# A change to a kernel

A Trainium2 kernel in raw Bass. Each change is traced through the code before it is run; then its result is given, and at the end why.

## The inputs

From the reference program:

~~~python
kernel_name = 'mk_gnn_preln_d4_gnn_r32_3507f9'
~~~

The reference program's inputs, by name, type and shape:

~~~text
x: float32 [3125, 256]
src: int32 [50000]
dst: int32 [50000]
edge_weight: float32 [50000]
edge_weight_n2: float32 [50000]
L0_gnn_W1: float32 [256, 512]
L0_gnn_b1: float32 [512]
L0_gnn_g1: float32 [512]
L0_gnn_bt1: float32 [512]
L0_gnn_W2: float32 [512, 256]
L0_gnn_b2: float32 [256]
L0_gnn_g2: float32 [256]
L0_gnn_bt2: float32 [256]
L0_gnn_eps_gin: float32 []
L1_gnn_gamma: float32 [256]
L1_gnn_beta: float32 [256]
L1_gnn_W_in: float32 [256, 256]
L1_gnn_b_in: float32 [256]
L1_gnn_W_out: float32 [256, 256]
L1_gnn_b_out: float32 [256]
L1_gnn_W_x2i: float32 [512, 512]
L1_gnn_b_x2i: float32 [512]
L1_gnn_W_h2h: float32 [256, 512]
L2_gnn_eps: float32 [1]
L2_gnn_W1: float32 [256, 256]
L2_gnn_b1: float32 [256]
L2_gnn_g1: float32 [256]
L2_gnn_be1: float32 [256]
L2_gnn_W2: float32 [256, 256]
L2_gnn_b2: float32 [256]
L2_gnn_g2: float32 [256]
L2_gnn_be2: float32 [256]
L3_gnn_W1: float32 [512, 512]
L3_gnn_b1: float32 [512]
L3_gnn_W2: float32 [512, 256]
L3_gnn_b2: float32 [256]
~~~

## The kernel

This version passes the check below. Parts that the changes do not touch are left out, as marked.

~~~python
import concourse.bass as bass
from concourse import mybir
from contextlib import ExitStack
P = 128
N = 3125
D = 256
E = 50000
EP = 125
EC = E // EP
NB = -(-N // P)
LAST = N - (NB - 1) * P
NP = NB * P
SP_IT = 5
CH_IT = 2 * SP_IT
ITERS = -(-(E + NB * (P - 1)) // (P * CH_IT))
CHUNKS = ITERS * CH_IT
SB = 5
assert CH_IT % SB == 0 and EP * EC == E
LEAD = 2
HID = 512
W = 448
NT = -(-N // W)
LN_EPS = 1e-5
SC = 10
SIT = EC // (2 * SC)
NORM_AT = 4
SPLIT = 5
RING = 5
PIT = SIT - NORM_AT
ROUNDS = EC // (PIT * RING)
COLS = ROUNDS * RING
FIELDS = 7
PARTS = FIELDS - 2
assert PIT * COLS == EC
MID = N // 2
PFS = 3
GROUP = 5
def rows(t):
    return LAST if t == NB - 1 else P
def width(n):
    return min(W, N - n * W)
def cols(n):
    return slice(n * W, n * W + width(n))
def gnn_kernel(nc, a, out):
    f32, bf16, f16, i32 = mybir.dt.float32, mybir.dt.bfloat16, mybir.dt.float16, mybir.dt.int32
    ALU, ACT, AX = mybir.AluOpType, mybir.ActivationFunctionType, mybir.AxisListType
    ds = bass.ds
    table = nc.dram_tensor("table", [N, D], f32).ap()
    qtable = nc.dram_tensor("qtable", [N, HID], f32).ap()
    xpark = nc.dram_tensor("xpark", [N, D], f32).ap()
    degrow = nc.dram_tensor("degrow", [1, N], f32).ap()
    recs_dram = [nc.dram_tensor(f"recs_{k}", [P * CHUNKS, 4], f32).ap() for k in range(SPLIT)]
    ctx = ExitStack()
    with ctx:
        def sb(name, shape, dt):
            return ctx.enter_context(nc.sbuf_tensor(name, shape, dt))
        def sem(name):
            return ctx.enter_context(nc.semaphore(name))
        def sems(name, n):
            return [sem(f"{name}{k}") for k in range(n)]
        x = sb("x", [P, NB * D], f32)
        xt = x[:, :].rearrange("p (t f) -> p t f", t=NB)
        TTm = sb("TT", [P, 2 * N], f32)
        TT = TTm[:, :].rearrange("p (k n) -> p k n", k=2)
        acc = sb("acc", [P, 2 * 3 * NP], f32)
        sums = [acc[:, o * 3 * NP:(o + 1) * 3 * NP].rearrange("p (k n) -> p k n", k=3) for o in range(2)]
        Hm = sb("H", [P, 4 * NP + 260], f32)
        H = Hm[:, 0:4 * NP].rearrange("p (k n) -> p k n", k=4)
        Tm = Hm[:, 0:NB * D].rearrange("p (t f) -> p t f", t=NB)
# ... lines 70 to 76 left out
        W1e = Hm[:, w0:w0 + 2048].rearrange("p (k n) -> p k n", k=4)
        recs = [sb(f"rec{o}", [P, CHUNKS, 4], f32) for o in range(2)]
        Wm = sb("Wm", [P, 2048], f32)
        W1a = Wm[:, 0:1024].rearrange("p (k n) -> p k n", k=2)
        W2a = Wm[:, 1024:2048].rearrange("p (k n) -> p k n", k=4)
        W1c = Wm[:, 0:512].rearrange("p (k n) -> p k n", k=2)
        W2c = Wm[:, 512:1024].rearrange("p (k n) -> p k n", k=2)
        W2e = Wm[:, 1024:2048].rearrange("p (k n) -> p k n", k=4)
        b1bc = Wm[:, 0:HID]
        oh = sb("oh", [P, CH_IT, P], f32)
        iota1 = sb("iota1", [P, P], f32)
        ident = sb("ident", [P, P], f32)
        identb = sb("identb", [P, P], bf16)
        ones = sb("ones", [P, P], f32)
        stg_idx = sb("stg_idx", [P, CH_IT], i32)
        stg_lw = sb("stg_lw", [P, CH_IT, 3], f32)
        blk_tabs = sb("blk_tabs", [64, CHUNKS], i32)
        blk_tab = [blk_tabs[32 * o:32 * o + 1, :] for o in range(2)]
        vec = sb("vec", [P, 48], f32)
        lnst = sb("lnst", [P, GROUP, 6], f32)
        lnmv = sb("lnmv", [P, NB, 2], f32)
        lnr = sb("lnr", [P, NB], f32)
        lnb = sb("lnb", [P, NB], f32)
        bst = sb("bst", [P, 4, NT, 6], f32)
        bmv = sb("bmv", [P, 4, 2], f32)
        bA = sb("bA", [P, 4], f32)
        bC = sb("bC", [P, 4], f32)
        epst = sb("epst", [P, 1], f32)
        mask = acc[0:EP, 0:NB * EC // 2].bitcast(bf16).rearrange("p (b c) -> p b c", b=NB)
        run0 = NB * EC // 2
        run = acc[0:EP, run0:run0 + NB * EC].rearrange("p (b c) -> p b c", b=NB)
        key_i = [Hm[0:EP, 0:EC].bitcast(i32), Hm[0:EP, EC:2 * EC].bitcast(i32)]
        wts = [Hm[0:EP, 2 * EC:3 * EC], Hm[0:EP, 3 * EC:4 * EC]]
        ti = Hm[0:EP, 4 * EC:5 * EC].bitcast(i32)
# ... lines 111 to 151 left out
        AB, GT = quad[0:2], quad[2:4]
        U = sums[0]
        PT = acc[:, 0:NB * 3 * HID // 2].bitcast(bf16).rearrange("p (b r f) -> p b r f", b=NB, r=3)
# ... lines 155 to 158 left out
        QS = 5
# ... lines 160 to 162 left out
        deg = TT[:, 0, :]
        rdeg = TT[:, 1, :]
# ... lines 165 to 173 left out
        NVEC = len(VCOL) + 2
        def v(name, k=None):
            o, n = VCOL[name]
            return vec[:, o:o + n] if k is None else vec[:, o + k:o + k + 1]
        ps = [ctx.enter_context(nc.psum_tensor(f"ps{b}", [P, 512], f32)) for b in range(8)]
        flip_bank = ps[SB + 2][:, 0:P].bitcast(bf16).rearrange("p (c n) -> p c n", n=P)
        def spread_bank(c):
            return ps[SB + c % 2][:, :]
        def sum_bank(c):
            return ps[c % SB][:, :]
        CONSTS = 13
        edges_loaded = sem("edges_loaded")
# ... lines 186 to 212 left out
        bn_var = sem("bn_var")
        bn_std = sem("bn_std")
        bn_ready = sem("bn_ready")
        act_ready = sem("act_ready")
        staged = sem("staged")
        landed = sems("landed", SP_IT)
        hot = sem("hot")
        summed = sem("summed")
        added = sem("added")
        sums_clear = sem("sums_clear")
        last_clear = sem("last_clear")
        z_ready = sem("z_ready")
        scaled = sem("scaled")
        u_ready = sem("u_ready")
        deg_stored = sem("deg_stored")
        deg_loaded = sem("deg_loaded")
        parked = sem("parked")
        unparked = sem("unparked")
        q_stored = sems("q_stored", QS)
        wdiff = sem("wdiff")
        p_sum = sem("p_sum")
        p_hi = sem("p_hi")
        p_ready = sem("p_ready")
        flipped = sem("flipped")
        flip_copied = sem("flip_copied")
        spread = sem("spread")
        joined = sem("joined")
        relued = sem("relued")
        out_stored = sem("out_stored")
        fills = [0] * 8
        jobs = {}
        def plan(stage, count, banks=range(8)):
            banks = list(banks)
            jobs[stage] = []
            for k in range(count):
                b = banks[k % len(banks)]
                fills[b] += 1
                jobs[stage].append((b, fills[b]))
        TG = [(g, min(4, NB - 4 * g)) for g in range(-(-NB // 4))]
        for o in range(2):
            plan(f"count{o}", 1, [6 + o])
        plan("T0", 2 * len(TG), range(PARTS, 8))
        plan("up0", 4 * NT)
        plan("down0", 2 * NT)
        plan("back0", NB)
        plan("T1", 2 * len(TG))
        jobs["ab1"], jobs["gates1"] = [], []
        banks = iter(range(16 * NT))
        def plan_more(stage):
            for _ in range(4):
                b = next(banks) % 8
                fills[b] += 1
                jobs[stage].append((b, fills[b]))
        plan_more("ab1")
        for n in range(NT):
            if n + 1 < NT:
                plan_more("ab1")
            plan_more("gates1")
        plan("back1", NB)
        plan("T2", 2 * len(TG))
        plan("up2", 2 * NT)
        plan("down2", 2 * NT)
        plan("back2", NB)
        plan("T3", 2 * len(TG))
        plan("q3", NB)
        plan("p3", NB)
        plan("down3", 2 * NT)
        plan("back3", NB)
        def wait_filled(eng, stage, k):
            b, c = jobs[stage][k]
            eng.wait_ge(filled[b], c)
            return ps[b]
        def wait_emptied(eng, stage, k):
            b, c = jobs[stage][k]
            eng.wait_ge(emptied[b], c)
        def bank(stage, k):
            return jobs[stage][k][0]
        def block_starts(eng, o, row, first, count):
            at = row * CH_IT + first
            return nc.values_load_multi_w_load_instructions(
                blk_tab[o][:, ds(at, count)], engines=[eng], min_val=0, max_val=(NB - 1) * P,
                skip_runtime_bounds_check_because="a count of blocks times their nodes")[1]
        def iterations(eng, n, body, between=None):
            with eng.Fori(n * ITERS, (n + 1) * ITERS - 1) as i:
                body(i, False)
            if between is not None:
                between()
            body((n + 1) * ITERS - 1, True)
        def ahead(i, j, d, last):
            if j + d < SP_IT:
                return i, j + d
            return None if last else (i + 1, j + d - SP_IT)
        PASSES = [(0, None, 0), (0, 1, 0), (1, 2, 1), (1, 1, 0), (0, None, 0)]
        ORDER = ["count1", "count0", "T0", "up0", "down0", "back0", "T1", "ab1", "gates1", "back1", "T2", "up2",
                 "down2", "back2", "T3", "q3", "p3", "down3", "back3"]
        block = ctx.enter_context(nc.Block())
        @block.sync
        def _(sp):
            def edge_view(name):
                return a[name].rearrange("(p c) -> p c", p=EP)
            sp.dma_start(key_i[0], edge_view("dst")).then_inc(edges_loaded, 16)
            sp.dma_start(key_i[1], edge_view("src")).then_inc(edges_loaded, 16)
# ... lines 315 to 317 left out
            def tiles(dram):
                return (dram[0:nfull * P, :].rearrange("(t p) f -> p t f", p=P), dram[nfull * P:N, :])
            main, tail = tiles(a["x"])
            sp.dma_start(xt[:, 0:nfull, :], main).then_inc(x_loaded, 16)
# ... lines 322 to 325 left out
            sp.dma_start(vec[:, eps_col[0]:eps_col[0] + 1],
                         a["L0_gnn_eps_gin"].to_broadcast([P, 1])).then_inc(vec_loaded, 16)
            sp.dma_start(vec[:, eps_col[2]:eps_col[2] + 1],
                         a["L2_gnn_eps"].to_broadcast([P, 1])).then_inc(vec_loaded, 16)
            def weight(dst, name, s):
                sp.dma_start(dst, a[name].rearrange("(k p) n -> p k n", p=P)).then_inc(s, 16)
# ... lines 332 to 336 left out
            def store_table(layer):
                for gidx in range(NB // GROUP):
                    sp.wait_ge(normed, layer * NB + (gidx + 1) * GROUP)
                    t0, t1 = gidx * GROUP, (gidx + 1) * GROUP
                    full = min(t1, nfull)
                    sp.dma_start(table[t0 * P:full * P, :].rearrange("(t p) f -> p t f", p=P),
                                 Tm[:, t0:full, :]).then_inc(tab_written, 16)
                sp.dma_start(table[nfull * P:N, :], Tm[0:LAST, nfull, :]).then_inc(tab_written, 16)
            store_table(0)
            for k in range(SPLIT):
                sp.wait_ge(sc_done[k], 16 * (EC // SPLIT))
                sp.dma_start(recs[1][:, :, :] if k == 0 else part[k - 1],
                             recs_dram[k].rearrange("(p c) r -> p c r", p=P)).then_inc(rec_loaded, 16)
            sp.wait_ge(added, CHUNKS + SB)
            sp.dma_start(degrow, sums[0][0:1, 2, 0:N]).then_inc(deg_stored, 16)
            b, c = jobs["down0"][-1]
            sp.wait_ge(filled[b], c)
            weight(W1c, "L2_gnn_W1", w_loaded[2])
            weight(W2c, "L2_gnn_W2", w_loaded[2])
            weight(W2e, "L3_gnn_W2", w_loaded[3])
            weight(Win, "L1_gnn_W_in", w_loaded[1])
            weight(Wout, "L1_gnn_W_out", w_loaded[1])
            weight(Wx2i, "L1_gnn_W_x2i", w_loaded[1])
            weight(Wh2h, "L1_gnn_W_h2h", w_loaded[1])
            store_table(1)
            store_table(2)
            b, c = jobs["gates1"][-1]
            sp.wait_ge(filled[b], c)
            weight(W1e, "L3_gnn_W1", w_loaded[3])
            b, c = jobs["down2"][-1]
            sp.wait_ge(filled[b], c)
            sp.dma_start(b1bc, a["L3_gnn_b1"].rearrange("(o n) -> o n", o=1).to_broadcast([P, HID])).then_inc(b1_loaded, 16)
            sp.wait_ge(normed, 4 * NB)
            main, tail = tiles(xpark)
            sp.dma_start(main, xt[:, 0:nfull, :]).then_inc(parked, 16)
            sp.dma_start(tail, xt[0:LAST, nfull, :]).then_inc(parked, 16)
            for t in range(NB):
                wait_emptied(sp, "q3", t)
                sp.dma_start(qtable[t * P:t * P + rows(t), :], qst[0:rows(t), t % QS, :]).then_inc(q_stored[t % QS], 16)
            b, c = jobs["p3"][-1]
            sp.wait_ge(filled[b], c)
            sp.wait_ge(deg_stored, 16)
            sp.dma_start(deg, degrow.to_broadcast([P, N])).then_inc(deg_loaded, 16)
            sp.wait_ge(parked, 32)
            sp.wait_ge(summed, 5 * CHUNKS + CH_IT)
            sp.dma_start(xt[:, 0:nfull, :], main).then_inc(unparked, 16)
            sp.dma_start(xt[0:LAST, nfull, :], tail).then_inc(unparked, 16)
            for gidx in range(NB // GROUP):
                for t in range(gidx * GROUP, (gidx + 1) * GROUP):
                    wait_emptied(sp, "back3", t)
                t0, t1 = gidx * GROUP, (gidx + 1) * GROUP
                full = min(t1, nfull)
                sp.dma_start(out[t0 * P:full * P, :].rearrange("(t p) f -> p t f", p=P),
                             xt[:, t0:full, :]).then_inc(out_stored, 16)
            sp.dma_start(out[nfull * P:N, :], xt[0:LAST, nfull, :]).then_inc(out_stored, 16)
            sp.wait_ge(out_stored, 16 * (NB // GROUP + 1))
        @block.gpsimd
        def _(pool):
            nc.gpsimd.memset(zeros, 0.0).then_inc(consts, 1)
# ... lines 396 to 416 left out
            def scatter_stage(i):
                for q in range(2):
                    pool.wait_ge(sc_staged[q], i + 1)
                    pool.sem_inc(stages_begun, 1)
                    for k in range(SC):
                        s = q * SC + k
                        if not isinstance(i, int) or s >= SPLIT:
                            pool.wait_ge(sc_done[k % SPLIT], 16 * (2 * q + k // SPLIT) + i * (32 * SC // SPLIT))
                            pool.sem_inc(stages_begun, 1)
                        pool.indirect_dma_start(
                            out=recs_dram[k % SPLIT],
                            out_offset=bass.IndirectOffsetOnAxis(ap=sst_idx[:, s:s + 1], axis=0),
                            in_=sst_rec[:, s, :], in_offset=None).then_inc(sc_done[k % SPLIT], 16)
            def gathers(n, src, dst):
                with pool.Fori(n * ITERS, (n + 1) * ITERS) as i:
                    for j in range(SP_IT):
                        pool.wait_ge(staged, i * SP_IT + j + 1)
                        pool.sem_inc(stages_begun, 1)
                        for c in (2 * j, 2 * j + 1):
                            pool.indirect_dma_start(
                                out=dst[:, c, :], out_offset=None, in_=src,
                                in_offset=bass.IndirectOffsetOnAxis(ap=stg_idx[:, c:c + 1], axis=0)
                            ).then_inc(landed[j], 16)
            def table_ready(layer):
                pool.wait_ge(tab_written, 16 * (NB // GROUP + 1) * (layer + 1))
            def clear(which):
                nc.gpsimd.memset(acc[:, which * 3 * NP:(which + 1) * 3 * NP], 0.0).then_inc(sums_clear, 1)
            def all_filled(st):
                b, c = jobs[st][-1]
                pool.wait_ge(filled[b], c)
# ... lines 447 to 455 left out
            for k in range(SPLIT - 1):
                nc.gpsimd.tensor_tensor(recs[1][:, :, :], recs[1][:, :, :], part[k], ALU.add).then_inc(merged, 1)
                pool.wait_ge(merged, k + 1)
            clear(1)
            all_filled("back0")
            pool.wait_ge(deg_stored, 16)
            clear(0)
            table_ready(1)
# ... lines 464 to 476 left out
        def _(act):
            def stage_half(i, q):
                uses = 2 * SC // SPLIT
                if not isinstance(i, int):
                    for k in range(SPLIT):
                        act.wait_ge(sc_done[k], i * (16 * uses) + (0 if q else -8 * uses))
                c0 = i * (2 * SC) + q * SC
                nc.scalar.copy(sst_idx[:, q * SC:(q + 1) * SC], slot[:, ds(c0, SC)])
                nc.scalar.copy(sst_rec[:, q * SC:(q + 1) * SC, :], erec[:, ds(c0, SC), :]).then_inc(sc_staged[q], 1)
            def stage_scatter(first, end):
                with act.Fori(first, end) as i:
                    for q in range(2):
                        stage_half(i, q)
            def weigh(n, m, c):
                act.wait_ge(lo_made, n + 1)
                for k in range(1, 4):
                    last = nc.scalar.activation(val_ring[:, c, k, :], lo_ring[:, c, :], ACT.Copy,
                                                scale=held[:, m, c, 3 + k:4 + k])
                last.then_inc(weighed, 1)
            def deviations(n, t0, m):
                act.wait_ge(ln_ready, n)
                nc.scalar.activation(lnr[:, t0:t0 + m], lnmv[:, t0:t0 + m, 1], ACT.Sqrt,
                                     bias=epst[:, 0:1], scale=1.0).then_inc(std_ready, 1)
            def norm_blocks(n, t0, m):
                act.wait_ge(ln_ready, n)
                for t in range(t0, t0 + m):
                    r = rows(t)
                    nc.scalar.activation(Tm[0:r, t, :], xt[0:r, t, :], ACT.Relu, bias=lnb[0:r, t:t + 1],
                                         scale=lnr[0:r, t:t + 1]).then_inc(normed, 1)
            def norm_rows(layer):
                for g in range(NB // GROUP):
                    n = (layer - 1) * (NB // GROUP) + g + 1
                    deviations(2 * n + 1, g * GROUP, GROUP)
                    norm_blocks(2 * n + 2, g * GROUP, GROUP)
            def take_transposes(layer):
                st = f"T{layer}"
                for g in range(len(TG)):
                    src = wait_filled(act, st, 2 * g)
                    n = min(512, N - 512 * g)
                    nc.scalar.copy(TT[:, 0, 512 * g:512 * g + n], src[:, 0:n]).then_inc(emptied[bank(st, 2 * g)], 1)
            def stage_pair(i, n, j):
                act.wait_ge(summed, i * CH_IT + 2 * j + 2)
                c0 = (i - n * ITERS) * CH_IT + 2 * j
                o = PASSES[n][0]
                nc.scalar.copy(stg_lw[:, 2 * j:2 * j + 2, :], recs[o][:, ds(c0, 2), 1:4])
                nc.scalar.copy(stg_idx[:, 2 * j:2 * j + 2], recs[o][:, ds(c0, 2), 0]).then_inc(staged, 1)
            def stage_pass(n):
                if PASSES[n][0] == 1:
                    act.wait_ge(merged, SPLIT - 1)
                with act.Fori(n * ITERS, (n + 1) * ITERS) as i:
                    for j in range(SP_IT):
                        stage_pair(i, n, j)
            def take_products(st, bias, dst, nf):
                for n in range(NT):
                    for f in range(nf):
                        src = wait_filled(act, st, n * nf + f)
                        nc.scalar.activation(dst[:, f, cols(n)], src[:, 0:width(n)], ACT.Identity, bias=v(bias, f),
                                             scale=1.0).then_inc(emptied[bank(st, n * nf + f)], 1)
            def bn_deviation(k, nf):
                act.wait_ge(bn_var, k)
                nc.scalar.activation(bA[:, 0:nf], bmv[:, 0:nf, 1], ACT.Sqrt, bias=epst[:, 0:1],
                                     scale=1.0).then_inc(bn_std, 1)
                act.wait_ge(bn_ready, k)
            def scale_tiles(dst, nf, func):
                for n in range(NT):
                    for f in range(nf):
                        nc.scalar.activation(dst[:, f, cols(n)], dst[:, f, cols(n)], func, bias=bC[:, f:f + 1],
                                             scale=bA[:, f:f + 1]).then_inc(act_ready, 1)
            act.sem_inc(flip_copied, 1)
            act.wait_ge(order_ready, 1)
# ... lines 547 to 579 left out
            for n in range(NT):
                if n >= 2:
                    act.wait_ge(u_ready, n - 1)
                for f in range(4):
                    src = wait_filled(act, "gates1", n * 4 + f)
# ... lines 585 to 598 left out
            for t in range(NB):
                src = wait_filled(act, "q3", t)
                if t >= QS:
                    act.wait_ge(q_stored[t % QS], 16 * (t // QS))
                nc.scalar.copy(qst[0:rows(t), t % QS, :], src[0:rows(t), :]).then_inc(
                    emptied[bank("q3", t)], 1)
            def p_part(t, part3):
                nc.scalar.copy(PT[0:rows(t), t, part3, :], pf[t % PFS][0:rows(t), :]).then_inc(p_hi, 1)
            for t in range(NB + 1):
                if t < NB:
# ... lines 609 to 615 left out
            def flips(i, j):
                l = i - 4 * ITERS
                act.wait_ge(flipped, l * SP_IT + j + 1)
                act.wait_ge(spread, l * CH_IT + 2 * j + 2)
                nc.scalar.copy(ohT[:, 2 * j:2 * j + 2, :], flip_bank).then_inc(flip_copied, 1)
            def relus(i, j):
                for c in (2 * j, 2 * j + 1):
                    act.wait_ge(joined, (i - 4 * ITERS) * CH_IT + c + 3)
                    nc.scalar.activation(hbuf[:, c, :], hbuf[:, c, :], ACT.Relu).then_inc(relued, 1)
# ... lines 625 to 628 left out
            relus(4 * ITERS, 0)
            def body4(i, last):
                for j in range(SP_IT):
                    for d, do in ((4, lambda i, j: stage_pair(i, 4, j)), (2, flips), (1, relus)):
                        if (nxt := ahead(i, j, d, last)) is not None:
                            do(*nxt)
            iterations(act, 4, body4)
        @block.vector
        def _(dve):
            nstep = [0]
            def link(ins):
                nstep[0] += 1
                ins.then_inc(vstep, 1)
                dve.wait_ge(vstep, nstep[0])
            V = nc.vector
            def sort(o):
# ... lines 645 to 670 left out
                V.tensor_tensor(tot[0:EP, 1:NB], ends[0:EP, 1:NB], ends[0:EP, 0:NB - 1],
                                ALU.subtract).then_inc(totals_ready, 1)
                cnt = wait_filled(dve, f"count{o}", 0)
                link(V.tensor_scalar(srti[:, :], cnt[:, 32:32 + NB], float(P - 1), None, ALU.add))
                link(V.tensor_scalar(srti[:, :], srti[:, :], 7, 7, ALU.arith_shift_right, ALU.logical_shift_left))
# ... lines 676 to 678 left out
                link(V.tensor_tensor(off[e], bend[e], padded[e], ALU.subtract))
                V.tensor_tensor(off[e], off[e], cnt[e, 0:NB], ALU.add).then_inc(emptied[bank(f"count{o}", 0)], 1)
                wait_emptied(dve, f"count{o}", 0)
                link(V.tensor_tensor(off[e], off[e], ends[e], ALU.subtract))
                link(V.scalar_tensor_tensor(off[e], off[e], -1.0, tot[e], ALU.add, ALU.add))
# ... lines 684 to 699 left out
                dve.wait_ge(order_ready, 2 - o)
            def ln_stats(g, back=None):
                stats = []
                for t in range(g * GROUP, (g + 1) * GROUP + 2):
                    if back is not None and t < (g + 1) * GROUP:
                        add_back(back, t)
                    if g * GROUP <= t - 1 < (g + 1) * GROUP:
                        r = rows(t - 1)
                        if back is not None:
                            wait_emptied(dve, back, t - 1)
                        V.bn_stats(lnst[0:r, (t - 1) % GROUP, :], xt[0:r, t - 1, :]).then_inc(vstep, 1)
                        nstep[0] += 1
# ... lines 712 to 717 left out
            def ln_scale(n, sl):
                dve.wait_ge(std_ready, n)
                dve.wait_ge(ln_ready, 2 * n - 1)
                link(V.reciprocal(lnr[:, sl], lnr[:, sl]))
                V.scalar_tensor_tensor(lnb[:, sl], lnmv[:, sl, 0], -1.0, lnr[:, sl], ALU.mult,
                                       ALU.mult).then_inc(ln_ready, 1)
            def layer_norm(layer, back):
                for g in range(NB // GROUP):
                    ln_stats(g, back).then_inc(ln_ready, 1)
                    ln_scale((layer - 1) * (NB // GROUP) + g + 2, slice(g * GROUP, (g + 1) * GROUP))
            def add_back(st, t):
                r = rows(t)
                src = wait_filled(dve, st, t)
                V.tensor_tensor(xt[0:r, t, :], xt[0:r, t, :], src[0:r, 0:D], ALU.add).then_inc(
                    emptied[bank(st, t)], 1)
            def take_transposes(layer):
                st = f"T{layer}"
                for g in range(len(TG)):
                    src = wait_filled(dve, st, 2 * g + 1)
                    n = min(512, N - 512 * g)
                    V.tensor_copy(TT[:, 1, 512 * g:512 * g + n], src[:, 0:n]).then_inc(emptied[bank(st, 2 * g + 1)], 1)
                wait_emptied(dve, st, 2 * len(TG) - 2)
                wait_emptied(dve, st, 2 * len(TG) - 1)
            def make_hot(i, j, wcol):
                dve.wait_ge(staged, i * SP_IT + j + 1)
                for c in (2 * j, 2 * j + 1):
                    if wcol is None:
                        last = V.tensor_scalar(oh[:, c, :], iota1[:, :], stg_lw[:, c, 0:1], None, ALU.is_equal)
                    else:
                        last = V.tensor_scalar(oh[:, c, :], iota1[:, :], stg_lw[:, c, 0:1], stg_lw[:, c, wcol:wcol + 1],
                                               ALU.is_equal, ALU.mult)
                last.then_inc(hot, 1)
            def add_chunk(i, c, dst, block0, slots):
                dve.wait_ge(summed, i * CH_IT + c + 1 + CH_IT)
                dve.wait_ge(added, i * CH_IT + c + SB)
                at = dst[:, 0:slots, ds(block0, P)]
                src = sum_bank(c)[:, 0:slots * P].rearrange("p (k n) -> p k n", k=slots)
                V.tensor_tensor(at, at, src, ALU.add).then_inc(added, 1)
            def sum_pass(n):
                o, wcol, d = PASSES[n]
                def body(i, last):
                    first = block_starts(mybir.EngineType.DVE, o, i - n * ITERS, 0, CH_IT)
                    for j in range(SP_IT):
                        if (nxt := ahead(i, j, LEAD, last)) is not None:
                            make_hot(*nxt, wcol)
                        for c in (2 * j, 2 * j + 1):
                            add_chunk(i, c, sums[d], first[c], 3)
                for j in range(LEAD):
                    make_hot(n * ITERS, j, wcol)
                iterations(dve, n, body)
                dve.wait_ge(added, (n + 1) * CHUNKS + SB)
            def gin_input(col):
                for n in range(NT):
                    for k in range(2):
                        V.scalar_tensor_tensor(sums[0][:, k, cols(n)], TT[:, k, cols(n)], vec[:, col:col + 1],
                                               sums[0][:, k, cols(n)], ALU.mult, ALU.add).then_inc(z_ready, 1)
            def bn_scale(k, nf, gamma, beta):
                for f in range(nf):
                    last = V.bn_aggr(bmv[:, f, :], bst[:, f, :, :].rearrange("p n s -> p (n s)"))
                last.then_inc(bn_var, 1)
                dve.wait_ge(bn_std, k)
                dve.wait_ge(bn_var, k)
                link(V.reciprocal(bA[:, 0:nf], bA[:, 0:nf]))
                link(V.tensor_tensor(bA[:, 0:nf], bA[:, 0:nf], v(gamma), ALU.mult))
                link(V.tensor_tensor(bC[:, 0:nf], bmv[:, 0:nf, 0], bA[:, 0:nf], ALU.mult))
                V.tensor_tensor(bC[:, 0:nf], v(beta), bC[:, 0:nf], ALU.subtract).then_inc(bn_ready, 1)
            def stats_of(st, src, nf):
                last = None
                for n in range(NT):
                    for f in range(nf):
                        wait_emptied(dve, st, n * nf + f)
                        last = V.bn_stats(bst[:, f, n, :], src[:, f, cols(n)])
                link(last)
            def place_edges():
# ... lines 792 to 806 left out
            def take_order():
                dve.wait_ge(placed, 1)
                p = [ps[k][:, 0:CHUNKS] for k in range(PARTS)]
                V.tensor_scalar(recs[0][:, :, 0], p[0], float(MID), None, ALU.add)
                V.tensor_copy(recs[0][:, :, 1], p[1])
                link(V.tensor_copy(recs[0][:, :, 2], p[2]))
                link(V.tensor_tensor(recs[0][:, :, 2], recs[0][:, :, 2], p[3], ALU.add))
                V.tensor_tensor(recs[0][:, :, 2], recs[0][:, :, 2], p[4], ALU.add).then_inc(rec0_ready, 1)
            dve.sem_inc(added, SB)
            dve.sem_inc(joined, 2)
# ... lines 817 to 827 left out
            ln_scale(1, slice(0, NB))
            V.memset(recs[0][:, :, 3], 0.0)
            place_edges()
            take_order()
            dve.wait_ge(vec_loaded, 16 * NVEC)
            V.tensor_scalar(vec[:, eps_col[0]:eps_col[0] + 1], vec[:, eps_col[0]:eps_col[0] + 1], 1.0, None, ALU.add)
            link(V.tensor_scalar(vec[:, eps_col[2]:eps_col[2] + 1], vec[:, eps_col[2]:eps_col[2] + 1], 1.0, None,
                                 ALU.add))
            dve.wait_ge(sc_staged[1], SIT)
            take_transposes(0)
            dve.wait_ge(sums_clear, 1)
            for k in range(SPLIT):
                dve.wait_ge(sc_done[k], 16 * (EC // SPLIT))
            sum_pass(0)
            gin_input(eps_col[0])
            stats_of("up0", H, 4)
            bn_scale(1, 4, "L0_gnn_g1", "L0_gnn_bt1")
            for n in range(NT):
                for f in range(2):
                    k = n * 2 + f
                    src = wait_filled(dve, "down0", k)
                    V.scalar_tensor_tensor(U[:, f, cols(n)], src[:, 0:width(n)], v("L0_gnn_b2", f), TT[:, f, cols(n)],
                                           ALU.add, ALU.add).then_inc(emptied[bank("down0", k)], 1)
            stats_of("down0", U, 2)
            bn_scale(2, 2, "L0_gnn_g2", "L0_gnn_bt2")
            layer_norm(1, "back0")
            take_transposes(1)
            for n in range(NT):
                for f in range(2):
                    last = V.bn_stats(bst[:, f, n, :], TT[:, f, cols(n)])
            link(last)
            bn_scale(3, 2, "L1_gnn_gamma", "L1_gnn_beta")
# ... lines 860 to 862 left out
            def finish(n):
                w, q = width(n), n % 2
                wait_emptied(dve, "gates1", 4 * n + 3)
                t = AB[q][:, 0:2, 0:w]
                link(V.tensor_tensor(t, TT[:, :, cols(n)], GT[q][:, 2:4, 0:w], ALU.subtract))
                link(V.tensor_tensor(t, t, GT[q][:, 0:2, 0:w], ALU.mult))
                V.tensor_tensor(U[:, 0:2, cols(n)], t, GT[q][:, 2:4, 0:w], ALU.add).then_inc(u_ready, 1)
            def linear_in(n):
                if n >= 2:
                    dve.wait_ge(u_ready, n - 1)
                for q in range(2):
                    for f in range(2):
                        src = wait_filled(dve, "ab1", 4 * n + 2 * q + f)
                        V.scalar_tensor_tensor(AB[n % 2][:, 2 * q + f, 0:width(n)], sums[q][:, 2, cols(n)],
                                               v("L1_gnn_b_out" if q else "L1_gnn_b_in", f), src[:, 0:width(n)],
                                               ALU.mult, ALU.add).then_inc(emptied[bank("ab1", 4 * n + 2 * q + f)], 1)
            def shift(n):
                for q in range(2):
                    for k in range(2):
                        if n == 0:
                            dve.wait_ge(scaled, 2 * q + k + 1)
                        V.scalar_tensor_tensor(sums[q][:, k, cols(n)], sums[q][:, 2, cols(n)], bC[:, k:k + 1],
                                               sums[q][:, k, cols(n)], ALU.mult, ALU.add).then_inc(z_ready, 1)
            shift(0)
            for n in range(NT):
# ... lines 888 to 908 left out
            def p_written(t, part3):
                return max(1, 2 * t) if part3 == 0 else min(2 * t + 3, 2 * NB)
            for t in range(NB + 2):
                if t < NB:
                    r = rows(t)
                    src = wait_filled(dve, "p3", t)
                    if t >= PFS:
                        dve.wait_ge(p_ready, t - PFS + 1)
                    V.tensor_tensor(pf[t % PFS][0:r, :], src[0:r, :], b1bc[0:r, :],
                                    ALU.add).then_inc(emptied[bank("p3", t)], 1)
                if 1 <= t <= NB:
                    r, p = rows(t - 1), pf[(t - 1) % PFS]
                    dve.wait_ge(p_hi, p_written(t - 1, 0))
                    V.tensor_tensor(p[0:r, :], p[0:r, :], PT[0:r, t - 1, 0, :], ALU.subtract).then_inc(p_sum, 1)
                if t >= 2:
                    r, p = rows(t - 2), pf[(t - 2) % PFS]
                    dve.wait_ge(p_hi, p_written(t - 2, 1))
                    V.tensor_tensor(PT[0:r, t - 2, 2, :], p[0:r, :], PT[0:r, t - 2, 1, :],
# ... lines 927 to 932 left out
            def hots(i, j):
                make_hot(i, j, None)
            def join(i, j):
                dve.wait_ge(landed[j], 32 * i + 32)
                for c in (2 * j, 2 * j + 1):
                    dve.wait_ge(spread, (i - 4 * ITERS) * CH_IT + c + 1 + CH_IT)
                    V.tensor_tensor(hbuf[:, c, :], hbuf[:, c, :], spread_bank(c), ALU.add).then_inc(joined, 1)
            def add_hidden(i, j, start):
                for c in (2 * j, 2 * j + 1):
                    add_chunk(i, c, H, start[c], 4)
            hots(4 * ITERS, 0)
            hots(4 * ITERS, 1)
            join(4 * ITERS, 0)
            def body4(i, last):
                first = block_starts(mybir.EngineType.DVE, 0, i - 4 * ITERS, 0, CH_IT)
                for j in range(SP_IT):
                    if (nxt := ahead(i, j, 2, last)) is not None:
                        hots(*nxt)
                    if j >= 1:
                        add_hidden(i, j - 1, first)
                    if (nxt := ahead(i, j, 1, last)) is not None:
                        join(*nxt)
                add_hidden(i, SP_IT - 1, first)
            def degrees():
                dve.wait_ge(deg_loaded, 16)
                link(V.tensor_scalar(rdeg, deg, 1e-8, None, ALU.add))
                link(V.reciprocal(rdeg, rdeg))
            iterations(dve, 4, body4, degrees)
            dve.wait_ge(added, 5 * CHUNKS + SB)
            for n in range(NT):
                for f in range(2):
                    k = n * 2 + f
                    src = wait_filled(dve, "down3", k)
                    b, c = jobs["down3"][k]
                    V.scalar_tensor_tensor(U[:, f, cols(n)], deg[:, cols(n)], v("L3_gnn_b2", f), src[:, 0:width(n)],
                                           ALU.mult, ALU.add).then_inc(emptied[b], 1)
                    dve.wait_ge(emptied[b], c)
                    V.tensor_tensor(U[:, f, cols(n)], U[:, f, cols(n)], rdeg[:, cols(n)], ALU.mult).then_inc(u_ready, 1)
            dve.wait_ge(unparked, 32)
            for t in range(NB):
                add_back("back3", t)
        @block.tensor
        def _(pe):
            mm = nc.tensor.matmul
            def take_bank(st, k):
                b, c = jobs[st][k]
                if c > 1:
                    pe.wait_ge(emptied[b], c - 1)
                return ps[b]
            def done(ins, st, k):
                ins.then_inc(filled[bank(st, k)], 1)
            def counts(o, turn):
                pe.wait_ge(totals_ready, turn)
                dst = take_bank(f"count{o}", 0)
                tot = srt[0:EP, 1, :]
                mm(dst[0:EP, 0:NB], tri, tot, start=True, stop=True)
                done(mm(dst[:, 32:32 + NB], ones[0:EP, :], tot, start=True, stop=True), f"count{o}", 0)
            def transposes(layer):
                st = f"T{layer}"
                for g, (g0_, m) in enumerate(TG):
                    pe.wait_ge(normed, layer * NB + 4 * g + m)
                    for k in range(2):
                        dst = take_bank(st, 2 * g + k)
                        for t in range(4 * g, 4 * g + m):
                            r = rows(t)
                            o = (t - 4 * g) * P
                            last = nc.tensor.transpose(dst[:, o:o + r], Tm[0:r, t, k * P:(k + 1) * P],
                                                       ident[0:r, 0:r])
                        done(last, st, 2 * g + k)
            def back(st, ready, count):
                for t in range(NB):
                    r = rows(t)
                    pe.wait_ge(ready, count(min(NT - 1, (t * P + r - 1) // W)))
                    dst = take_bank(st, t)
                    for k in range(2):
                        last = nc.tensor.transpose(dst[0:r, k * P:(k + 1) * P], U[:, k, t * P:t * P + r],
                                                   ident[:, :])
                    done(last, st, t)
            def drained():
                for b in range(8):
                    if fills_at[0][b]:
                        pe.wait_ge(emptied[b], fills_at[0][b])
            fills_at = [[0] * 8]
            def before(stage):
                b0 = [0] * 8
                for name in ORDER[:ORDER.index(stage)]:
                    for b, c in jobs[name]:
                        b0[b] = max(b0[b], c)
                fills_at[0] = b0
                drained()
            def sum_pass(n):
                with pe.Fori(n * ITERS, (n + 1) * ITERS) as i:
                    for j in range(SP_IT):
                        pe.wait_ge(hot, i * SP_IT + j + 1)
                        pe.wait_ge(landed[j], 32 * i + 32)
                        for c in (2 * j, 2 * j + 1):
                            pe.wait_ge(added, i * CH_IT + c + 1)
                            for k in range(3):
                                lhs = rowsbuf[:, c, k * P:(k + 1) * P] if k < 2 else ones[:, :]
                                last = mm(sum_bank(c)[:, k * P:(k + 1) * P], lhs, oh[:, c, :], start=True, stop=True)
                            last.then_inc(summed, 1)
                pe.wait_ge(added, (n + 1) * CHUNKS + SB)
            def products(st, n, nf, terms, k0=0):
                for f in range(nf):
                    dst = take_bank(st, k0 + f)
                    for m, (w, src) in enumerate(terms):
                        last = mm(dst[:, 0:width(n)], w[:, f * P:(f + 1) * P], src, start=(m == 0),
                                  stop=(m == len(terms) - 1))
                    done(last, st, k0 + f)
            def up(st, w, nf, z0):
                for n in range(NT):
                    pe.wait_ge(z_ready, z0 + 2 * (n + 1))
                    products(st, n, nf, [(w[:, k, :], sums[0][:, k, cols(n)]) for k in range(2)], n * nf)
            def down(st, w, nk, a0):
                for n in range(NT):
                    if a0 is not None:
                        pe.wait_ge(act_ready, a0 + nk * (n + 1))
                    products(st, n, 2, [(w[:, k, :], H[:, k, cols(n)]) for k in range(nk)], n * 2)
            pe.sem_inc(summed, CH_IT)
            pe.sem_inc(spread, CH_IT)
            pe.sem_inc(used, RING)
            pe.wait_ge(consts, CONSTS)
            counts(1, 1)
            counts(0, 2)
            pe.wait_ge(order_ready, 2)
            for k in range(PARTS):
                mm(ps[k][:, 0:CHUNKS], zero16[:, 0:P], zero16, start=True, stop=False)
            with pe.Fori(0, PIT) as i:
                for k0 in range(COLS):
                    c = k0 % RING
                    pe.wait_ge(made, i * COLS + k0 + 2)
                    pe.wait_ge(weighed, i * COLS + k0 + 1)
# ... lines 1065 to 1075 left out
            up("up0", W1a, 4, 0)
            down("down0", W2a, 4, 0)
            back("back0", act_ready, lambda n: 4 * NT + 2 * (n + 1))
            transposes(1)
            before("ab1")
            sum_pass(1)
            sum_pass(2)
            pe.wait_ge(w_loaded[1], 64)
            pe.wait_ge(act_ready, 8 * NT)
            def linear_in(n):
                pe.wait_ge(z_ready, 2 * NT + 4 * (n + 1))
                if n >= 2:
                    pass
                for q, w in ((0, Win), (1, Wout)):
                    products("ab1", n, 2, [(w[:, k, :], sums[q][:, k, cols(n)]) for k in range(2)], 4 * n + 2 * q)
            linear_in(0)
            for n in range(NT):
                if n + 1 < NT:
                    linear_in(n + 1)
                for f in range(4):
                    b, c = jobs["ab1"][4 * n + f]
                    pe.wait_ge(emptied[b], c)
                products("gates1", n, 4, [(Wx2i[:, k, :], AB[n % 2][:, k, 0:width(n)]) for k in range(4)]
                         + [(Wh2h[:, k, :], TT[:, k, cols(n)]) for k in range(2)], 4 * n)
            back("back1", u_ready, lambda n: n + 1)
            transposes(2)
            before("up2")
# ... lines 1103 to 1111 left out
            for st, w in (("q3", 2), ("p3", 0)):
                if st == "p3":
                    pe.wait_ge(wdiff, 1)
                for t in range(NB):
                    r = rows(t)
                    dst = take_bank(st, t)
                    for k in range(2):
                        last = mm(dst[0:r, :], TT[:, k, t * P:t * P + r], W1e[:, w + k, :], start=(k == 0),
                                  stop=(k == 1))
                    done(last, st, t)
            before("down3")
            pe.wait_ge(p_ready, NB)
            def flip(i, j):
                l = i - 4 * ITERS
                pe.wait_ge(hot, i * SP_IT + j + 1)
                pe.wait_ge(flip_copied, l * SP_IT + j + 1)
                for c in range(2):
                    last = nc.tensor.transpose(flip_bank[:, c, :], ohb[:, 2 * j + c, :, 1], identb[:, :])
                last.then_inc(flipped, 1)
            def spread_pair(i, j, starts):
                l = i - 4 * ITERS
                pe.wait_ge(flip_copied, l * SP_IT + j + 2)
                for c in (2 * j, 2 * j + 1):
                    pe.wait_ge(joined, l * CH_IT + c + 1)
                    for part3 in range(3):
                        last = mm(spread_bank(c), ohT[:, c, :],
                                  PTf[:, ds(starts[c % 2] * (3 * HID // P) + part3 * HID, HID)], start=(part3 == 0),
                                  stop=(part3 == 2))
                    last.then_inc(spread, 1)
            def sum_hidden(i, j):
                l = i - 4 * ITERS
                pe.wait_ge(relued, l * CH_IT + 2 * j + 2)
                for c in (2 * j, 2 * j + 1):
                    pe.wait_ge(added, i * CH_IT + c + 1)
                    for k in range(4):
                        last = mm(sum_bank(c)[:, k * P:(k + 1) * P], hbuf[:, c, k * P:(k + 1) * P], oh[:, c, :],
                                  start=True, stop=True)
                    last.then_inc(summed, 1)
            PEE = mybir.EngineType.PE
            flip(4 * ITERS, 0)
            flip(4 * ITERS, 1)
            spread_pair(4 * ITERS, 0, block_starts(PEE, 0, 0, 0, 2))
            def body4(i, last):
                l = i - 4 * ITERS
                first = block_starts(PEE, 0, l, 2, CH_IT - 2)
                if not last:
                    first = (*first, *block_starts(PEE, 0, l + 1, 0, 2))
                for j in range(SP_IT):
                    if (nxt := ahead(i, j, 1, last)) is not None:
                        spread_pair(*nxt, first[2 * j:2 * j + 2])
                    if (nxt := ahead(i, j, 2, last)) is not None:
                        flip(*nxt)
                    sum_hidden(i, j)
            iterations(pe, 4, body4)
            pe.wait_ge(added, 5 * CHUNKS + SB)
            down("down3", W2e, 4, None)
            back("back3", u_ready, lambda n: NT + 2 * (n + 1))
_IN2D = {"L0_gnn_eps_gin": (1, 1), "L2_gnn_eps": (1, 1)}
_NAMES = ["x", "src", "dst", "edge_weight", "edge_weight_n2", "L0_gnn_W1", "L0_gnn_b1", "L0_gnn_g1", "L0_gnn_bt1",
          "L0_gnn_W2", "L0_gnn_b2", "L0_gnn_g2", "L0_gnn_bt2", "L0_gnn_eps_gin", "L1_gnn_gamma", "L1_gnn_beta",
          "L1_gnn_W_in", "L1_gnn_b_in", "L1_gnn_W_out", "L1_gnn_b_out", "L1_gnn_W_x2i", "L1_gnn_b_x2i",
          "L1_gnn_W_h2h", "L2_gnn_eps", "L2_gnn_W1", "L2_gnn_b1", "L2_gnn_g1", "L2_gnn_be1", "L2_gnn_W2", "L2_gnn_b2",
          "L2_gnn_g2", "L2_gnn_be2", "L3_gnn_W1", "L3_gnn_b1", "L3_gnn_W2", "L3_gnn_b2"]
def kernel(**inputs):
    import numpy as np
    import concourse.bacc as bacc
    from concourse import mybir as mb
    from concourse.bass_utils import run_bass_kernel_spmd
    nc = bacc.Bacc("TRN2", target_bir_lowering=False, num_devices=1)
    arrays, aps = {}, {}
    for name in _NAMES:
        arr = np.ascontiguousarray(inputs[name])
# ... lines 1184 to 1186 left out
        aps[name] = nc.dram_tensor(f"in_{name}", arr.shape, mb.dt.from_np(arr.dtype), kind="ExternalInput").ap()
    out = nc.dram_tensor("out_x", (N, D), mb.dt.float32, kind="ExternalOutput").ap()
    gnn_kernel(nc, aps, out)
    r = run_bass_kernel_spmd(nc, [arrays], core_ids=[0])
    return r.results[0]["out_x"]
~~~

## The check

Each version is built for the chip and then run in the instruction-level simulator with its race detector on. The run must end, and the outputs must be finite and agree with the reference within bounds. A version can fail by a data race, a semaphore race, a deadlock, NaN or inf, wrong values, a read of memory that it has not written, or a refusal by the build. The simulator fills memory that was never written with NaN and refuses most reads of bytes that still belong to an earlier tile.

## Change 1, to the kernel above

~~~diff
--- before.py
+++ after.py
@@ -41,6 +41,8 @@
     return min(W, N - n * W)
 def cols(n):
     return slice(n * W, n * W + width(n))
+def ended_by(n):
+    return [t for t in range(NB) if (t * P + rows(t) - 1) // W == n]
 def gnn_kernel(nc, a, out):
     f32, bf16, f16, i32 = mybir.dt.float32, mybir.dt.bfloat16, mybir.dt.float16, mybir.dt.int32
     ALU, ACT, AX = mybir.AluOpType, mybir.ActivationFunctionType, mybir.AxisListType
@@ -49,6 +51,7 @@
     qtable = nc.dram_tensor("qtable", [N, HID], f32).ap()
     xpark = nc.dram_tensor("xpark", [N, D], f32).ap()
     degrow = nc.dram_tensor("degrow", [1, N], f32).ap()
+    rdegrow = nc.dram_tensor("rdegrow", [1, N], f32).ap()
     recs_dram = [nc.dram_tensor(f"recs_{k}", [P * CHUNKS, 4], f32).ap() for k in range(SPLIT)]
     ctx = ExitStack()
     with ctx:
@@ -92,6 +95,7 @@
         stg_lw = sb("stg_lw", [P, CH_IT, 3], f32)
         blk_tabs = sb("blk_tabs", [64, CHUNKS], i32)
         blk_tab = [blk_tabs[32 * o:32 * o + 1, :] for o in range(2)]
+        rdeg_sq = sb("rdeg_sq", [EP, N // EP], f32)
         vec = sb("vec", [P, 48], f32)
         lnst = sb("lnst", [P, GROUP, 6], f32)
         lnmv = sb("lnmv", [P, NB, 2], f32)
@@ -225,6 +229,7 @@
         scaled = sem("scaled")
         u_ready = sem("u_ready")
         deg_stored = sem("deg_stored")
+        rdeg_ready = sem("rdeg_ready")
         deg_loaded = sem("deg_loaded")
         parked = sem("parked")
         unparked = sem("unparked")
@@ -276,8 +281,8 @@
         plan("T3", 2 * len(TG))
         plan("q3", NB)
         plan("p3", NB)
-        plan("down3", 2 * NT)
-        plan("back3", NB)
+        plan("down3", 2 * NT, range(6))
+        plan("back3", NB, (6, 7))
         def wait_filled(eng, stage, k):
             b, c = jobs[stage][k]
             eng.wait_ge(filled[b], c)
@@ -292,11 +297,9 @@
             return nc.values_load_multi_w_load_instructions(
                 blk_tab[o][:, ds(at, count)], engines=[eng], min_val=0, max_val=(NB - 1) * P,
                 skip_runtime_bounds_check_because="a count of blocks times their nodes")[1]
-        def iterations(eng, n, body, between=None):
+        def iterations(eng, n, body):
             with eng.Fori(n * ITERS, (n + 1) * ITERS - 1) as i:
                 body(i, False)
-            if between is not None:
-                between()
             body((n + 1) * ITERS - 1, True)
         def ahead(i, j, d, last):
             if j + d < SP_IT:
@@ -349,6 +352,8 @@
                              recs_dram[k].rearrange("(p c) r -> p c r", p=P)).then_inc(rec_loaded, 16)
             sp.wait_ge(added, CHUNKS + SB)
             sp.dma_start(degrow, sums[0][0:1, 2, 0:N]).then_inc(deg_stored, 16)
+            sp.wait_ge(deg_stored, 16)
+            sp.dma_start(rdeg_sq[:, :], degrow.rearrange("o (p c) -> (o p) c", p=EP)).then_inc(deg_loaded, 16)
             b, c = jobs["down0"][-1]
             sp.wait_ge(filled[b], c)
             weight(W1c, "L2_gnn_W1", w_loaded[2])
@@ -358,6 +363,8 @@
             weight(Wout, "L1_gnn_W_out", w_loaded[1])
             weight(Wx2i, "L1_gnn_W_x2i", w_loaded[1])
             weight(Wh2h, "L1_gnn_W_h2h", w_loaded[1])
+            sp.wait_ge(rdeg_ready, 2)
+            sp.dma_start(rdegrow.rearrange("o (p c) -> (o p) c", p=EP), rdeg_sq[:, :]).then_inc(deg_stored, 16)
             store_table(1)
             store_table(2)
             b, c = jobs["gates1"][-1]
@@ -375,8 +382,9 @@
                 sp.dma_start(qtable[t * P:t * P + rows(t), :], qst[0:rows(t), t % QS, :]).then_inc(q_stored[t % QS], 16)
             b, c = jobs["p3"][-1]
             sp.wait_ge(filled[b], c)
-            sp.wait_ge(deg_stored, 16)
+            sp.wait_ge(deg_stored, 32)
             sp.dma_start(deg, degrow.to_broadcast([P, N])).then_inc(deg_loaded, 16)
+            sp.dma_start(rdeg, rdegrow.to_broadcast([P, N])).then_inc(deg_loaded, 16)
             sp.wait_ge(parked, 32)
             sp.wait_ge(summed, 5 * CHUNKS + CH_IT)
             sp.dma_start(xt[:, 0:nfull, :], main).then_inc(unparked, 16)
@@ -840,6 +848,10 @@
                 dve.wait_ge(sc_done[k], 16 * (EC // SPLIT))
             sum_pass(0)
             gin_input(eps_col[0])
+            dve.wait_ge(deg_loaded, 16)
+            V.tensor_scalar(rdeg_sq[:, :], rdeg_sq[:, :], 1e-8, None, ALU.add).then_inc(rdeg_ready, 1)
+            dve.wait_ge(rdeg_ready, 1)
+            V.reciprocal(rdeg_sq[:, :], rdeg_sq[:, :]).then_inc(rdeg_ready, 1)
             stats_of("up0", H, 4)
             bn_scale(1, 4, "L0_gnn_g1", "L0_gnn_bt1")
             for n in range(NT):
@@ -953,12 +965,9 @@
                     if (nxt := ahead(i, j, 1, last)) is not None:
                         join(*nxt)
                 add_hidden(i, SP_IT - 1, first)
-            def degrees():
-                dve.wait_ge(deg_loaded, 16)
-                link(V.tensor_scalar(rdeg, deg, 1e-8, None, ALU.add))
-                link(V.reciprocal(rdeg, rdeg))
-            iterations(dve, 4, body4, degrees)
+            iterations(dve, 4, body4)
             dve.wait_ge(added, 5 * CHUNKS + SB)
+            dve.wait_ge(deg_loaded, 48)
             for n in range(NT):
                 for f in range(2):
                     k = n * 2 + f
@@ -968,8 +977,11 @@
                                            ALU.mult, ALU.add).then_inc(emptied[b], 1)
                     dve.wait_ge(emptied[b], c)
                     V.tensor_tensor(U[:, f, cols(n)], U[:, f, cols(n)], rdeg[:, cols(n)], ALU.mult).then_inc(u_ready, 1)
-            dve.wait_ge(unparked, 32)
-            for t in range(NB):
+                if n == 1:
+                    dve.wait_ge(unparked, 32)
+                for t in ended_by(n - 1):
+                    add_back("back3", t)
+            for t in ended_by(NT - 1):
                 add_back("back3", t)
         @block.tensor
         def _(pe):
@@ -999,8 +1011,8 @@
                             last = nc.tensor.transpose(dst[:, o:o + r], Tm[0:r, t, k * P:(k + 1) * P],
                                                        ident[0:r, 0:r])
                         done(last, st, 2 * g + k)
-            def back(st, ready, count):
-                for t in range(NB):
+            def back(st, ready, count, blocks=range(NB)):
+                for t in blocks:
                     r = rows(t)
                     pe.wait_ge(ready, count(min(NT - 1, (t * P + r - 1) // W)))
                     dst = take_bank(st, t)
@@ -1045,8 +1057,7 @@
                     products(st, n, nf, [(w[:, k, :], sums[0][:, k, cols(n)]) for k in range(2)], n * nf)
             def down(st, w, nk, a0):
                 for n in range(NT):
-                    if a0 is not None:
-                        pe.wait_ge(act_ready, a0 + nk * (n + 1))
+                    pe.wait_ge(act_ready, a0 + nk * (n + 1))
                     products(st, n, 2, [(w[:, k, :], H[:, k, cols(n)]) for k in range(nk)], n * 2)
             pe.sem_inc(summed, CH_IT)
             pe.sem_inc(spread, CH_IT)
@@ -1164,8 +1175,10 @@
                     sum_hidden(i, j)
             iterations(pe, 4, body4)
             pe.wait_ge(added, 5 * CHUNKS + SB)
-            down("down3", W2e, 4, None)
-            back("back3", u_ready, lambda n: NT + 2 * (n + 1))
+            for n in range(NT):
+                products("down3", n, 2, [(W2e[:, k, :], H[:, k, cols(n)]) for k in range(4)], n * 2)
+                back("back3", u_ready, lambda n: NT + 2 * (n + 1), ended_by(n - 1))
+            back("back3", u_ready, lambda n: NT + 2 * (n + 1), ended_by(NT - 1))
 _IN2D = {"L0_gnn_eps_gin": (1, 1), "L2_gnn_eps": (1, 1)}
 _NAMES = ["x", "src", "dst", "edge_weight", "edge_weight_n2", "L0_gnn_W1", "L0_gnn_b1", "L0_gnn_g1", "L0_gnn_bt1",
           "L0_gnn_W2", "L0_gnn_b2", "L0_gnn_g2", "L0_gnn_bt2", "L0_gnn_eps_gin", "L1_gnn_gamma", "L1_gnn_beta",
~~~

### Trace

1. The hunks, in order.
- `ended_by(n)` is new: the blocks whose last node lies in column tile n.
- DRAM `rdegrow` [1, 3125], SBUF `rdeg_sq` [125, 25] f32 and semaphore `rdeg_ready` are added.
- `plan("down3")` moves to banks 0-5 and `plan("back3")` to banks 6 and 7.
- `iterations` loses `between`.
- SP: a wait on `deg_stored`, a load of `rdeg_sq`, later a store to `rdegrow`, then a threshold of 32 and a DMA into `rdeg`; `deg_loaded` now totals 48.
- DVE: add and reciprocal on `rdeg_sq` after `gin_input`; `degrees` is removed; a wait for 48; `add_back` is interleaved with the down3 loop.
- PE: `back` takes `blocks`; `down` always waits; down3 and back3 are interleaved.

2. Constants. N = 3125, so NB = 25, NT = ceil(3125/448) = 7, and N // EP = 25 exactly. ITERS = ceil(53175/1280) = 42 and CHUNKS = 420. In `degrow.rearrange("o (p c) -> (o p) c", p=EP)` the sizes are 1, 125, 25; the step of o is 3125 = 125 * 25, so (o p) merges into one dim, matching [125, 25]. Both DMAs are f32 to f32 on the SP queue with contiguous 100-byte runs. The add and reciprocal are ordinary VectorE operations in SBUF, with source and destination on the same partitions.

3. Can `deg_stored` be met by the wrong DMA? The first store adds 16 and SP waits 16 before the next use. The second store comes after `sp.wait_ge(rdeg_ready, 2)`, by which time the first has fully landed. Pool's `wait_ge(deg_stored, 16)` is therefore decided by the first store alone, and SP's 32 needs both. The load of `rdeg_sq` reads `degrow` only after its completion count, which is the ordering the Trainium skill's DMA page requires.

4. Can `deg_loaded` mix its three DMAs? DVE's `wait_ge(deg_loaded, 16)` precedes both `rdeg_ready` increments. The two broadcasts follow `deg_stored` 32, hence `rdeg_ready` 2, hence that wait. Only the first DMA can supply the 16. The final 48 is the total of all three, so sharing between the last two is harmless.

5. DVE chain on `rdeg_sq`: load landed; `tensor_scalar` increments to 1; `dve.wait_ge(rdeg_ready, 1)` covers the same-engine read-after-write; `reciprocal` increments to 2; SP waits 2 and stores. Every writer and reader of the new buffer is in that chain.

6. Is there a cycle through SP? SP issues the `rdeg_sq` load after `added >= CHUNKS + SB` = 425, which is complete when DVE ends `sum_pass(0)`. DVE then waits 16, with nothing else in SP ahead of the load except the store. SP goes on to wait for the last down0 fill, which needs DVE's `stats_of` and `bn_scale`, reached after the load lands. SP's wait for `rdeg_ready` 2 stands before `store_table(1)`, whose `normed` counts come later on DVE and ACT. No cycle.

7. The value stored. `degrow` is row 0 of slot 2 of `sums[0]`: pass 0 multiplies `ones` by unweighted hots, so it is the in-degree. `gin_input` and U touch slots 0 and 1 only, and `clear(0)` waits `deg_stored`. The new value is 1/(deg + 1e-8) as before, computed on another layout. The order add, reciprocal, broadcast gives each column the same number.

8. `rdeg` is now written at the start of pass 4 instead of before its last iteration. Does something still use TT[:, 1]? SP waits for the last p3 fill, and q3 and p3 are the matmuls reading `TT[:, k, ...]`, in PE order. Buffers filled during q3 and p3 (`qst`, `pf`, PT) cannot lie in TT while those matmuls read it. `hbuf`, `ohT` and `oh` are live in the last iteration, when the former `degrees` overwrote this range, so they cannot overlap it in the passing version. DVE's T3 copies into TT[:, 1] precede the q3 reads through the `emptied` counts. Lines 111-151 are left out; the printed uses exclude an overlap.

9. The removed `degrees` took the wait of 16 with it. Its replacement, `dve.wait_ge(deg_loaded, 48)`, stands before the first read of `deg` and `rdeg`. `between` has no other caller among the printed ones.

10. PSUM counts. down3 job k uses bank k % 6 for 14 jobs; back3 job t uses bank 6 + t % 2 for 25 jobs. `plan` continues `fills`, so each bank's first job has c - 1 equal to its p3 count. Are banks 5-7 still busy from pass 4? `spread_bank` (5, 6) is read by `join`, which precedes the last `added` on the in-order DVE queue; PE waits 5 * 420 + 5 = 2105. `flip_bank` (7) is read by ACT, and PE waited `flip_copied` before the last spreads. Sum banks 0-4 are closed by `added`.

11. First trips, both sides. PE n=0: jobs 0, 1 into banks 0, 1; `ended_by(-1)` is empty. DVE n=0: empties both, `u_ready` goes 7 to 9. PE n=1: jobs 2, 3, then `ended_by(0)` = [0, 1, 2] (ends 127, 255, 383) with `u_ready` >= 9. Block 2 reuses bank 6 and needs block 0 emptied. DVE n=1 empties jobs 2, 3, already issued by PE, waits `unparked` 32, then adds 0, 1, 2. Does `unparked` depend on this loop? It needs `summed` and `parked`, behind SP's earlier waits, none of them on this loop. No hang.

12. Middle and last. n=3: jobs 6, 7 reuse banks 0, 1 emptied at n=0; then `ended_by(2)` needs 13, which is 7 + 2 * 3. DVE's n=3 writes U columns 1344-1791 while PE reads blocks ending below 1344: disjoint. `ended_by(5)` is 17 to 20 (20 ends at 2687) and `ended_by(6)` is 21 to 24 (24 ends at 3124), waiting 21 = 7 + 14. All 25 blocks appear once, in ascending order on PE and DVE.

13. Residual and output. `add_back` writes xt after `unparked`, and increments `emptied` in t order. SP's `wait_emptied(sp, "back3", t)` uses the new bank and count from `jobs`, so each group leaves after its five adds. The lambda's n is its own parameter. `down` without the None case has a number for down0; the down2 call is left out, and None was the down3 argument.

14. Space, in bytes per partition for printed tensors: 25600 + 25000 + 76800 + 52240 + 13440 + 8192 + 5120 + 1792 (iota, idents, ones) + 160 + 1680 + 1452 = 211476. `rdeg_sq` adds 100: 211576 against about 212,800, leaving about 1,200. Allocations in left-out lines could narrow this; nothing printed exceeds it.

15. Weighing: no fault was found on any printed line. The riskiest new access is the early DMA into `rdeg`, closed by the wait on `filled` of the last p3 job at SP and by the 48 at DVE. The interleave is next, closed by matching order on PE and DVE. The leftover risk is SBUF space. The forecast is that the version runs to the end with right values.

Verdict before the run: it passes the check (chance of passing: 87 in 100).

### Result

The version passed the check.

## Why change 1 passed

A near version deadlocked:

~~~text
DeadlockException: Deadlock detected!
simulate(): machine quiescent with 44 timeline(s) still parked — deadlock:
  core 0 I-211: parked on SemWait { wait: SyncWait { sync_type: semaphore, id: 144, ant_name: Some("emptied6"), wait_mode: sem_ge_imm, wait_value: Some(38), wait_reg: None }, receive_overhead_ns: 0 }
  core 0 I-5555: parked on SemWait { wait: SyncWait { sync_type: semaphore, id: 134, ant_name: Some("filled4"), wait_mode: sem_ge_imm, wait_value: Some(38), wait_reg: None }, receive_overhead_ns: 7 }
[cut]
~~~

From that version to this one:

~~~diff
--- before.py
+++ after.py
@@ -978,9 +978,9 @@
                     dve.wait_ge(emptied[b], c)
                     V.tensor_tensor(U[:, f, cols(n)], U[:, f, cols(n)], rdeg[:, cols(n)], ALU.mult).then_inc(u_ready, 1)
-                if n == 2:
+                if n == 1:
                     dve.wait_ge(unparked, 32)
-                for t in ended_by(n - 2):
+                for t in ended_by(n - 1):
                     add_back("back3", t)
-            for t in ended_by(NT - 2) + ended_by(NT - 1):
+            for t in ended_by(NT - 1):
                 add_back("back3", t)
         @block.tensor
~~~

The place most easily broken is the interleaving of down3 and back3 over only two back3 banks. After down3 tile 1, PE runs `back("back3", ..., ended_by(n - 1))`, which is blocks 0, 1 and 2 on banks 6, 7, 6. Block 2 reuses bank 6, so `pe.wait_ge(emptied[b], c - 1)` waits until DVE has added block 0.

`for t in ended_by(n - 1):` on DVE supplies that add after tile 1, whose down3 jobs PE has already issued. `unparked` does not depend on this loop.

The near version used `ended_by(n - 2)`, so after tile 1 DVE had no block to add and went on to tile 2. Tile 2 begins with down3 job 4 on bank 4, which PE issues only after block 2.

Counting `plan` and `plan_more` calls, banks 4 and 6 each hold 37 fills before these stages. Job 4 is therefore fill 38 (`filled4` at 38), and block 2, fill 39, needs `emptied6` at 38. Both values are in the message. Likely I-5555 is DVE; I-211 is PE or SP, since SP's `wait_emptied(sp, "back3", t)` for block 0 also wants 38.

The rule is from the code: the consumer must empty a bank before waiting on work that its producer issues after reusing it.

On a chip. No chip run of this version is shown, and a pass in the simulator leaves that open.

The trace in hindsight. The forecast was right. Step 11 decided it: it saw that "Block 2 reuses bank 6 and needs block 0 emptied" and that DVE adds 0, 1, 2 after jobs "already issued by PE". The near version breaks exactly that order. The block ranges, `u_ready` values and byte sum recount correctly. Step 15 ranked the `rdeg` DMA above the interleave; the near run shows the interleave failing when DVE lags one tile further. Step 8 on TT overlap, step 13 on the down2 call and step 14 on space rested partly on left-out lines; the pass settles those doubts for the simulator.

To carry over. When two stages are interleaved on a producer and a consumer, with few PSUM banks for one stage, run the first trip in which a bank is reused and check that the consumer empties it before waiting on a fill the producer issues later.
